# A change to a kernel

A Trainium2 kernel in raw Bass. Each change is traced through the code before it is run; then its result is given, and at the end why.

## The inputs

From the reference program:

~~~python
kernel_name = 'mk_cond_seq_d1_seqx_r4_1f72d1'
~~~

The reference program's inputs, by name, type and shape:

~~~text
x: float32 [16, 256, 288]
cond_1152: float32 [16, 288]
L0_cond_w_mod: float32 [288, 1728]
L0_cond_b_mod: float32 [1728]
L0_cond_w_qkv: float32 [288, 864]
L0_cond_b_qkv: float32 [864]
L0_cond_g_q: float32 [18]
L0_cond_g_k: float32 [18]
L0_cond_w_proj: float32 [288, 288]
L0_cond_b_proj: float32 [288]
L0_cond_w1: float32 [288, 1152]
L0_cond_b1: float32 [1152]
L0_cond_w2: float32 [1152, 288]
L0_cond_b2: float32 [288]
~~~

## The kernel

This version passes the check below. Parts that the changes do not touch are left out, as marked.

~~~python
import concourse.bass as bass
from concourse import mybir
from contextlib import ExitStack
F32 = mybir.dt.float32
F32R = mybir.dt.float32r
F16 = mybir.dt.float16
I32 = mybir.dt.int32
ALU = mybir.AluOpType
ACT = mybir.ActivationFunctionType
AX = mybir.AxisListType
BATCH, TOK, HID = 16, 256, 288
NH, HD, MLP = 16, 18, 1152
P = 128
TT = TOK // P
REST = HID - 2 * P
MT = MLP // P
QUADS = NH // 4
GROUPS = 2 * QUADS
MAXIMA = 2 * GROUPS
HALF = (3 * HID) // 2
VH = HID // 2
SLOT = 64
MROW = 3 * HD
EPS = 1e-6
RSQRT_SEED = float(0x5F3759DF)
CB = 96
CK = CB + 2
WIDE = 2 * P + CB
def cond_block_kernel(nc, x, cond, w_mod, b_mod, w_qkv, b_qkv, g_q, g_k, w_proj, b_proj, w1, b1, w2, b2, out):
    ctx = ExitStack()
    with ctx:
        def sb(name, shape, dt=F32):
            return ctx.enter_context(nc.sbuf_tensor(name, shape, dt))
        def sem(name):
            return ctx.enter_context(nc.semaphore(name))
        gates_dram = nc.dram_tensor("gates_scratch", [BATCH, 2, HID], F32).ap()
        bias_dram = nc.dram_tensor("bias_scratch", [BATCH, 2, 3 * HID], F32).ap()
# ... lines 38 to 44 left out
        w1_lo = sb("w1_lo", [P, 2, MLP], F32R)
# ... lines 46 to 75 left out
        ps_s0 = ctx.enter_context(nc.psum_tensor("ps_s0", [P, 1024], F32))
        ps_s1 = ctx.enter_context(nc.psum_tensor("ps_s1", [P, 1024], F32))
        ps_o = ctx.enter_context(nc.psum_tensor("ps_o", [P, 1024], F32))
        ps_m = ctx.enter_context(nc.psum_tensor("ps_m", [P, 1024], F32))
# ... lines 80 to 104 left out
        NEWTON = 11
        with ExitStack() as prep:
            def tmp(name, shape, dt=F32):
                return prep.enter_context(nc.sbuf_tensor(name, shape, dt))
            def tsem(name):
                return prep.enter_context(nc.semaphore(name))
# ... lines 111 to 144 left out
            SHIFT_SCALE = ((0, 1), (3, 4))
            with nc.Block() as block:
                @block.sync
                def _(sp):
                    def two_tiles(w):
                        return w[0:2 * P].rearrange("(k p) n -> p k n", p=P)
                    def last_rows(w):
                        return w[None, 2 * P:HID].broadcast_to([3, REST, w.shape[1]])
                    def load_wm(part):
                        cols = slice(part * 2 * HID, (part + 1) * 2 * HID)
                        sp.dma_start(wm[:, 0:2, cols], two_tiles(w_mod[:, cols])).then_inc(wm_in[part], 16)
                        sp.dma_start(wm[0:REST, 2, cols], w_mod[2 * P:HID, cols]).then_inc(wm_in[part], 16)
                    sp.dma_start(c_in[:, :], cond).then_inc(c_loaded, 16)
                    sp.dma_start(wm[REST:REST + 1, 2, :], b_mod.rearrange("(a n) -> a n", a=1)).then_inc(wm_in[0], 16)
                    load_wm(0)
                    sp.dma_start(wqs[:, 0:2, :], two_tiles(w_qkv)).then_inc(wq_in, 16)
# ... lines 161 to 183 left out
                def _(act):
# ... lines 185 to 189 left out
                    act.wait_ge(cT_turned, 1)
                    act.activation(e_T[:, 0:2, :], ps_m[:, 0:2 * BATCH].rearrange("p (k b) -> p k b", k=2), ACT.Exp, scale=-1.0).then_inc(silu_e, 1)
                    act.activation(e_T[0:REST, 2, :], ps_m[0:REST, 2 * BATCH:3 * BATCH], ACT.Exp, scale=-1.0).then_inc(silu_e, 1)
                    act.dma_start(b_rows[:, 0, :], b_proj.rearrange("(a n) -> a n", a=1)).then_inc(small_in, 16)
                    act.dma_start(b_rows[:, 1, :], b2.rearrange("(a n) -> a n", a=1)).then_inc(small_in, 16)
                    act.dma_start(b1_cols[:, :], b1.rearrange("(m p) -> p m", p=P), allow_slow_non_contiguous=True).then_inc(small_in, 16)
                    def keep_mod(n):
                        act.wait_ge(mod_done, n + 1)
                        act.activation(mod[:, n * HID:(n + 1) * HID], ps_s[n % 2][0:BATCH, 512 * (n // 2 % 2):512 * (n // 2 % 2) + HID],
                                       ACT.Copy).then_inc(mod_kept, 1)
                    keep_mod(0)
                    keep_mod(1)
                    act.wait_ge(w1_in, 32)
                    act.activation(w1_hi[:, 0, :], w1_raw[:, 0, :], ACT.Copy).then_inc(w1_hi_done, 1)
                    keep_mod(2)
                    act.activation(w1_hi[:, 1, :], w1_raw[:, 1, :], ACT.Copy).then_inc(w1_hi_done, 1)
                    act.activation(w1_c[0:CB, :], w1_rawc[:, :], ACT.Copy).then_inc(w1_hi_done, 1)
                    keep_mod(3)
                    act.wait_ge(wp_in, 32)
                    act.activation(wp_hi[:, :, :], wp_raw[:, 0:2, :], ACT.Copy).then_inc(wp_hi_done, 1)
                    act.activation(wp_c[0:CB, :], wp_raw[0:CB, 2, :], ACT.Copy).then_inc(wp_hi_done, 1)
                    keep_mod(4)
                    keep_mod(5)
                @block.gpsimd
                def _(pool):
# ... lines 215 to 233 left out
                    for n, (hi_done, count, dst, src, hi) in enumerate(low):
                        pool.wait_ge(hi_done, count)
                        pool.tensor_tensor(dst, src, hi.bitcast(F32), ALU.subtract).then_inc(pool_lo_done, 1)
                        pool.wait_ge(pool_lo_done, n + 1)
                @block.vector
                def _(dve):
# ... lines 240 to 244 left out
                    dve.memset(columns[CB:P, :, :], 0.0)
                    dve.memset(cT[REST:REST + 1, 2, :], 1.0).then_inc(ones_set, 1)
                    dve.wait_ge(silu_e, 2)
                    parts = ((e_T[:, 0:2, :], r_T[:, 0:2, :], ps_m[:, 0:2 * BATCH].rearrange("p (k b) -> p k b", k=2), cT[:, 0:2, :]),
# ... lines 249 to 255 left out
                    for _, inv, c_ps, dst in parts:
                        dve.tensor_tensor(dst, c_ps, inv, ALU.mult).then_inc(cT_kept, 1)
                    dve.wait_ge(g_in, 32)
                    dve.tensor_tensor(gprod[:, :], gqk[:, 0, :], gqk[:, 1, :], ALU.mult).then_inc(gains, 1)
                    dve.wait_ge(gains, 1)
                    dve.tensor_reduce(gmax[:, 0:1], gprod[:, :], AX.X, ALU.max, apply_absolute_value=True).then_inc(gains, 1)
# ... lines 262 to 266 left out
                    dve.wait_ge(gains, 5)
                    dve.tensor_scalar(gain[:, :], gprod[:, :], gmax[:, 2:3], None, ALU.mult).then_inc(gains, 1)
                    dve.wait_ge(bq_in, 16)
                    dve.tensor_reduce(bq_mean[:, :], bq_row[:, 0:2 * HID].rearrange("p (h d) -> p h d", d=HD),
# ... lines 271 to 275 left out
                    for k, rows in ((0, P), (1, P), (2, CB)):
                        dve.wait_ge(centred, 4)
                        w = wqs[0:rows, k, 0:2 * HID].rearrange("p (h d) -> p h d", d=HD)
                        dve.scalar_tensor_tensor(out=w, in0=head_mean[0:rows, k, :, None].broadcast_to([rows, 2 * NH, HD]),
                                                 scalar=-1.0 / HD, in1=w, op0=ALU.mult, op1=ALU.add).then_inc(centred, 1)
                    w = bq_row[:, 0:2 * HID].rearrange("p (h d) -> p h d", d=HD)
                    dve.scalar_tensor_tensor(out=w, in0=bq_mean[:, :, None].broadcast_to([1, 2 * NH, HD]),
                                             scalar=-1.0 / HD, in1=w, op0=ALU.mult, op1=ALU.add).then_inc(centred, 1)
                    def repeat_rest(n, chunk):
                        dve.wait_ge(mod_kept, chunk + 1)
                        last = mod[:, None, chunk * HID + 2 * P:(chunk + 1) * HID].broadcast_to([BATCH, 3, REST])
                        dve.tensor_copy(rest[:, n, :].rearrange("b (r n) -> b r n", r=3), last).then_inc(rest_kept, 1)
                    turned = ps_m[:, 64:64 + 4 * 3 * BATCH].rearrange("p (s c k b) -> p s c k b", s=2, c=2, k=3)
                    def keep_scale(s):
                        cols = columns[:, :, 3 * s:3 * s + 3].rearrange("p b k -> p k b")
                        dve.tensor_scalar_add(cols[:, 0:2, :], turned[:, s, 1, 0:2, :], 1.0).then_inc(columns_set, 1)
                        dve.tensor_scalar_add(cols[0:CB, 2, :], turned[0:CB, s, 1, 2, :], 1.0).then_inc(columns_set, 1)
                    repeat_rest(0, 1)
                    dve.wait_ge(centred, 8)
# ... lines 295 to 305 left out
                    dve.tensor_copy(shT[:, 0:2, :], turned[:, 0, 0, 0:2, :]).then_inc(shT_kept, 1)
                    dve.tensor_copy(shT[0:REST, 2, :], turned[0:REST, 0, 0, 2, :]).then_inc(shT_kept, 1)
                    keep_scale(0)
                    dve.wait_ge(wq_hi_done, 6)
                    for hi, lo, src in wq_moves:
                        dve.tensor_tensor(lo, src, hi.bitcast(F32), ALU.subtract).then_inc(split_lo, 1)
                    for dst, src in ((wq_c[2 * REST:CB, :, 0:HID], qk_c[2 * REST:CB]), (wq_c[2 * REST:CB, :, HID:HALF], v_c[2 * REST:CB])):
                        dve.tensor_tensor(dst, src, dst.bitcast(F32), ALU.subtract).then_inc(split_lo, 1)
                    dve.wait_ge(small_in, 48)
                    dve.tensor_copy(b_hi[:, :, :], b_rows[:, :, :]).then_inc(rows_hi, 1)
                    dve.wait_ge(rows_hi, 1)
                    dve.tensor_tensor(b_lo[:, :, :], b_rows[:, :, :], b_hi[:, :, :].bitcast(F32), ALU.subtract).then_inc(rows_lo, 1)
                    dve.wait_ge(brow_done, 1)
                    flat = ps_o[0:BATCH, :]
# ... lines 320 to 328 left out
                    for n, (hi, lo, src) in enumerate(pieces):
                        dve.tensor_tensor(lo, src, hi.bitcast(F32), ALU.subtract).then_inc(brow_kept, 1)
                    repeat_rest(1, 3)
                    repeat_rest(2, 4)
# ... lines 333 to 336 left out
                    dve.wait_ge(sh_split, 2)
                    dve.tensor_tensor(sh_lo[:, :, :], turned[:, 1, 0, 0:2, :], sh_hi[:, :, :].bitcast(F32), ALU.subtract).then_inc(sh_split, 1)
                    mid = slice(REST, 2 * REST)
                    dve.tensor_tensor(sh_c[mid, :], turned[mid, 1, 0, 2, :], sh_c[mid, :].bitcast(F32), ALU.subtract).then_inc(sh_split, 1)
                    dve.wait_ge(sh_split, 4)
                    dve.wait_ge(columns_set, 4)
# ... lines 343 to 353 left out
                    def modulate(n):
                        pe.wait_ge(wm_in[n // 2], 48 if n < 2 else 32)
                        if n >= 4:
                            pe.wait_ge(mod_kept, n - 3)
                        dst = ps_s[n % 2][0:BATCH, 512 * (n // 2 % 2):512 * (n // 2 % 2) + HID]
                        for k, rows in ((0, P), (1, P), (2, REST + 1)):
                            mm = pe.matmul(dst, cT[0:rows, k, :], wm[0:rows, k, n * HID:(n + 1) * HID], start=(k == 0), stop=(k == 2))
                        mm.then_inc(mod_done, 1)
                    def turn_mod(s):
                        pe.wait_ge(rest_kept, 2 * s + 1)
                        for c, chunk in enumerate(SHIFT_SCALE[s]):
                            for k, w in ((0, P), (1, P), (2, REST)):
                                src = mod[:, chunk * HID + k * P:chunk * HID + k * P + w]
                                if k == 2 and s + c > 0:
                                    src, w = rest[:, s + c - (1 - s), :], CB
                                col = 64 + ((2 * s + c) * 3 + k) * BATCH
                                mm = pe.transpose(ps_m[0:w, col:col + BATCH], src, ident[0:BATCH, 0:BATCH])
                        mm.then_inc(sh_turned, 1)
# ... lines 372 to 422 left out
        lt_hi = sb("lt_hi", [P, 2, TOK], F32R)
# ... lines 424 to 431 left out
        def place(j):
            return (2 * (j % 2) + j // 2) * TOK
        def is_last(n):
            return isinstance(n, int) and n == BATCH - 1
        def ps_up(c):
            return ps_o if is_last(c) else ps_m
        def reuse(eng, semaphore, per_sequence, n):
            if not (isinstance(n, int) and n == 0):
                eng.wait_ge(semaphore, per_sequence * n)
        def iterations(eng, body):
            def some(i):
                body(*(n if 0 <= n < BATCH else None for n in (i + 3, i + 2, i + 1, i, i - 1, i - 2)))
            for i in range(-3, 3):
                some(i)
            with eng.Fori(3, BATCH - 3) as i:
                body(i + 3, i + 2, i + 1, i, i - 1, i - 2)
            for i in range(BATCH - 3, BATCH + 2):
                some(i)
        x_t = x.rearrange("b (t p) n -> b p t n", p=P)
        out_t = out.rearrange("b (t p) n -> b p t n", p=P)
        with nc.Block() as block:
            @block.sync
            def _(sp):
                def body(l, q, a, b, c, d):
# ... lines 456 to 461 left out
                    if q is not None:
# ... lines 463 to 465 left out
                        reuse(sp, qkv_done, 2, q)
                        sp.dma_start(wq_c[CB:CK, :, :].bitcast(F32), bias_dram[q].rearrange("r (c n) -> r c n", c=2)).then_inc(bias_rows_in, 16)
                    if d is not None:
                        reuse(sp, gated2_ready, 2, d)
# ... lines 470 to 475 left out
                    if c is not None:
                        reuse(sp, lt_hi_kept, 3, c)
                        reuse(sp, lt_lo_kept, 3, c)
                        sp.dma_start(sc2[:, :], columns[:, c, 3:6]).then_inc(sc2_in, 16)
                        reuse(sp, gelu_done, MT, c)
# ... lines 481 to 498 left out
            def _(pe):
                def attend(a, b, filler):
                    def pv(g):
                        quad, kt = g // 2, g % 2
                        pe.wait_ge(exps_done, GROUPS * b + g + 1)
                        for j in range(4):
                            at = place(j)
                            mm = pe.matmul(ps_o[32 * j:32 * j + 32, quad * TOK:(quad + 1) * TOK], v[:, kt, 4 * quad + j, :],
                                           probs[:, g % 2, at:at + TOK], start=(kt == 0), stop=(kt == 1))
                        mm.then_inc(pv_done, 1)
                    filler(0)
                    pe.wait_ge(max_rows_in, 32 * (b + 1))
                    reuse(pe, gated1_ready, 2, b)
                    for g in range(GROUPS):
                        quad, kt = g // 2, g % 2
                        if g >= 2:
                            pe.wait_ge(exps_done, GROUPS * b + g - 1)
                        for j in range(4):
                            h = 4 * quad + j
                            at = SLOT * (h % 2)
                            mm = pe.matmul(ps_s[g % 2][:, place(j):place(j) + TOK], kT[at:at + MROW + 2, h // 2, kt * P:(kt + 1) * P],
                                           qT[at:at + MROW + 2, h // 2, :], start=True, stop=True)
                        mm.then_inc(scores_done, 1)
                        if g >= 1:
                            filler(g)
                        if g == 1:
                            pe.wait_ge(v_spread, 2 * (b + 1))
                            if a is not None:
                                pe.wait_ge(raw_kept, 2 * (a + 1))
                        if g >= 1:
                            pv(g - 1)
                    pv(GROUPS - 1)
                def turn(src, dst):
                    for k in range(3):
                        for t in range(TT):
                            rows = P if k < 2 else CB
                            mm = pe.transpose(dst[0:rows, k * TOK + t * P:k * TOK + (t + 1) * P], src[:, t, k * P:k * P + rows], ident[:, :])
                    return mm
                def turn_x(q, b):
                    pe.wait_ge(xhat_ready, 4 * (q + 1))
                    reuse(pe, raw_kept, 2, q)
                    if b is not None:
                        pe.wait_ge(oT_kept, 2 * (b + 1))
                    turn(xhat, ps_o).then_inc(x_turned, 1)
                def qkv(q, t, half):
                    if t == 0 and half == 0:
                        pe.wait_ge(xt_hi_kept, 3 * (q + 1))
                        pe.wait_ge(xt_lo_kept, 3 * (q + 1))
                        pe.wait_ge(bias_rows_in, 16 * (q + 1))
                    if t == 1 and half == 0:
                        pe.wait_ge(raw_kept, 2 * q + 1)
                    tok = slice(t * P, (t + 1) * P)
                    dst = ps_o[:, 512 * half:512 * half + HALF]
                    for k in range(2):
                        pe.matmul(dst, xt_hi[:, k, tok], wq_hi[:, k, half, :], start=(k == 0), stop=False)
                        pe.matmul(dst, xt_hi[:, k, tok], wq_lo[:, k, half, :], start=False, stop=False)
                        pe.matmul(dst, xt_lo[:, k, tok], wq_hi[:, k, half, :], start=False, stop=False)
                    mm = pe.matmul(dst, xt_c[0:CK, tok], wq_c[0:CK, half, :], start=False, stop=True)
                    if half == 1:
                        mm.then_inc(qkv_done, 1)
                def turn_qk(a, b, t):
                    pe.wait_ge(qk_hi_kept, 4 * a + 2 * t + 2)
                    pe.wait_ge(qk_lo_kept, 4 * a + 2 * t + 2)
                    if b is not None:
                        pe.wait_ge(exps_done, GROUPS * b + GROUPS - 1 + t)
                    dst = ps_s[t][:, :].bitcast(F16)
                    for c in range(2):
                        for j in range(NH // 2):
                            mm = pe.transpose(dst[:, c * 1024 + j * P:c * 1024 + (j + 1) * P],
                                              stack[:, t, c, 2 * j:2 * j + 2, :].rearrange("p h s -> p (h s)"), ident16[:, :])
                        mm.then_inc(qk_turned, 1)
                def maxima(a, first, last):
                    for u in range(first, last):
                        quad, qt, parity = u // 4, u // 2 % 2, u % 2
                        if u == 0:
                            pe.wait_ge(qk_kept, 4 * (a + 1))
                        if u >= 2:
# ... lines 576 to 582 left out
                def turn_max(a):
                    pe.wait_ge(max_split, 2 * (a + 1))
                    dst = ps_s1[:, :].bitcast(F16)
                    for t in range(TT):
                        mm = pe.transpose(dst[0:2 * NH, t * P:(t + 1) * P],
                                          max_parts[:, t].rearrange("p a s j -> p (a s j)"), ident16[:, :])
                    mm.then_inc(max_turned, 1)
                def turn_o_back(a, b):
                    pe.wait_ge(oT_kept, 2 * (b + 1))
                    pe.wait_ge(exps_done, GROUPS * (b + 1))
                    if a is not None:
                        pe.wait_ge(qk_kept, 4 * a + 2)
                    for t in range(TT):
                        for quad in range(QUADS):
                            mm = pe.transpose(ps_s0[:, t * 512 + quad * P:t * 512 + (quad + 1) * P],
                                              oT[:, quad * TOK + t * P:quad * TOK + (t + 1) * P], ident[:, :])
                        mm.then_inc(o_back, 1)
                def turn_o(b):
                    pe.wait_ge(o_normed, 3 * (b + 1))
                    turn(o_n, ps_s0).then_inc(o_turned, 1)
                def project(b, t):
                    if t == 0:
                        pe.wait_ge(ot_hi_kept, 2 * (b + 1))
                        pe.wait_ge(ot_lo_kept, 2 * (b + 1))
                    tok = slice(t * P, (t + 1) * P)
                    dst = ps_s0[:, 512 * t:512 * t + HID]
                    for k in range(2):
                        pe.matmul(dst, ot_hi[:, k, tok], wp_hi[:, k, :], start=(k == 0), stop=False)
                        pe.matmul(dst, ot_hi[:, k, tok], wp_lo[:, k, :], start=False, stop=False)
                        pe.matmul(dst, ot_lo[:, k, tok], wp_hi[:, k, :], start=False, stop=False)
                    pe.matmul(dst, ot_c[0:CK, tok], wp_c[0:CK, :], start=False, stop=True).then_inc(projected, 1)
                def turn_ln2(c):
                    pe.wait_ge(xhat2_ready, 4 * (c + 1))
                    if is_last(c):
                        pe.wait_ge(oT_kept, 2 * (c + 1))
                    else:
                        reuse(pe, gated2_ready, 2, c)
                    turn(xhat2, ps_up(c)).then_inc(ln2_turned, 1)
                def mlp_up(c, m):
                    if m == 0:
                        pe.wait_ge(lt_hi_kept, 3 * (c + 1))
                        pe.wait_ge(lt_lo_kept, 3 * (c + 1))
                    if m >= 2:
                        pe.wait_ge(gelu_done, MT * c + m - 1)
                    dst = ps_up(c)[:, 512 * (m % 2):512 * (m % 2) + TOK]
                    cols = slice(m * P, (m + 1) * P)
                    for k in range(2):
                        pe.matmul(dst, w1_hi[:, k, cols], lt_hi[:, k, :], start=(k == 0), stop=False)
                        pe.matmul(dst, w1_hi[:, k, cols], lt_lo[:, k, :], start=False, stop=False)
                        pe.matmul(dst, w1_lo[:, k, cols], lt_hi[:, k, :], start=False, stop=False)
                    pe.matmul(dst, w1_c[0:CB, cols], lt_c[0:CB, :], start=False, stop=True).then_inc(up_done, 1)
                def mlp_down(c, first, last):
                    if isinstance(c, int) and c == 0 and first == 0:
                        pe.wait_ge(w2_hi_done, 1)
                        pe.wait_ge(w2_lo_done, 1)
                    for n in range(first, last):
                        t, r = n // (3 * MT + 1), n % (3 * MT + 1)
                        dst = ps_m[:, 512 * (1 - t):512 * (1 - t) + HID]
                        tok = slice(t * P, (t + 1) * P)
                        if r == 0:
                            if is_last(c):
                                reuse(pe, gated2_ready, 2, c)
                            else:
                                pe.wait_ge(gelu_done, MT * c + MT - 1 + t)
                            pe.matmul(dst, ones2[:, :], w2_b[:, :], start=True, stop=False)
                            continue
                        m, part = (r - 1) // 3, (r - 1) % 3
                        if t == 0 and part == 0:
                            pe.wait_ge(g_hi_kept, MT * c + m + 1)
                        if t == 0 and part == 2:
                            pe.wait_ge(g_lo_kept, MT * c + m + 1)
                        g = g_lo if part == 2 else g_hi
                        w = w2_lo if part == 1 else w2_hi
                        mm = pe.matmul(dst, g[:, m, tok], w[:, m, :], start=False, stop=(r == 3 * MT))
                        if r == 3 * MT:
                            mm.then_inc(down_done, 1)
                def bias2_of_all():
                    for m in range(MT):
                        dst = ps_s1[:, m * BATCH:(m + 1) * BATCH]
                        cols = slice(m * P, (m + 1) * P)
                        for k in range(2):
                            pe.matmul(dst, w1_hi[:, k, cols], sh_hi[:, k, :], start=(k == 0), stop=False)
                            pe.matmul(dst, w1_hi[:, k, cols], sh_lo[:, k, :], start=False, stop=False)
                            pe.matmul(dst, w1_lo[:, k, cols], sh_hi[:, k, :], start=False, stop=False)
                        mm = pe.matmul(dst, w1_c[0:CB, cols], sh_c[:, :], start=False, stop=True)
                    mm.then_inc(bias2_done, 1)
                PIECE = 2 * (3 * MT + 1) // GROUPS
                def body(l, q, a, b, c, d):
                    Q, A, B, C, D = (n is not None for n in (q, a, b, c, d))
                    def filler(g):
                        if D:
                            mlp_down(d, g * PIECE, (g + 1) * PIECE)
                    def up(first, last):
                        if C:
                            for m in range(first, last):
                                mlp_up(c, m)
                    def max_of(first, last):
                        if A:
                            maxima(a, first, last)
                    first = isinstance(a, int) and a == 0
                    if B:
                        attend(a, b, filler)
                    else:
                        for g in range(GROUPS):
                            if C and g == 2:
                                turn_ln2(c)
                            filler(g)
                    if A:
                        turn_qk(a, b, 0)
                    if Q:
                        turn_x(q, b)
                    if A:
                        if isinstance(a, int) and a == 0:
                            pe.wait_ge(bias2_set, 1)
                        turn_qk(a, b, 1)
                    if C and B:
                        turn_ln2(c)
                    if B:
                        turn_o_back(a, b)
                    max_of(0, 2)
                    if Q:
                        qkv(q, 0, 0)
                    max_of(2, 4)
                    if Q:
                        qkv(q, 0, 1)
                    up(0, 2)
                    if B:
                        turn_o(b)
                    max_of(4, 6)
                    up(2, 3)
                    max_of(6, 8)
                    if Q and not first:
                        qkv(q, 1, 0)
                    max_of(8, 9)
                    if B:
                        project(b, 0)
                    max_of(9, 11)
                    if B:
                        project(b, 1)
                    max_of(11, 13)
                    up(3, 4)
                    max_of(13, 15)
                    up(4, 5)
                    max_of(15, 16)
                    if Q and not first:
                        qkv(q, 1, 1)
                    if A:
                        turn_max(a)
                    if Q and first:
                        qkv(q, 1, 0)
                        qkv(q, 1, 1)
                    up(5, 9)
                    if isinstance(q, int) and q == 0:
                        bias2_of_all()
                iterations(pe, body)
            @block.scalar
            def _(act):
                def exps(b, g):
                    act.wait_ge(scores_done, GROUPS * b + g + 1)
                    if g >= 2:
                        act.wait_ge(pv_done, GROUPS * b + g - 1)
                    act.activation(probs[:, g % 2, :], ps_s[g % 2][:, :], ACT.Exp, scale=score_scale[:, 0:1]).then_inc(exps_done, 1)
                def keep_oT(b, half):
                    act.wait_ge(pv_done, GROUPS * b + 4 * half + 4)
                    if half == 0:
                        reuse(act, o_back, 2, b)
                    act.activation(oT[:, half * 512:(half + 1) * 512], ps_o[:, half * 512:(half + 1) * 512], ACT.Copy).then_inc(oT_kept, 1)
                def keep_hi(n, ps, turned, scales_in, scales, hi, stacked, kept, used, used_per):
                    act.wait_ge(turned, n + 1)
                    act.wait_ge(scales_in, 16 * (n + 1))
                    reuse(act, used, used_per, n)
                    for k in range(2):
                        act.activation(hi[:, k, :], ps[:, k * TOK:(k + 1) * TOK], ACT.Copy, scale=scales[:, k:k + 1]).then_inc(kept, 1)
                    act.activation(stacked[0:CB, :], ps[0:CB, 512:512 + TOK], ACT.Copy, scale=scales[0:CB, 2:3]).then_inc(kept, 1)
                def keep_o_hi(b):
                    act.wait_ge(o_turned, b + 1)
                    reuse(act, projected, 2, b)
                    act.activation(ot_hi[:, :, :].rearrange("p k t -> p (k t)"), ps_s0[:, 0:512], ACT.Copy).then_inc(ot_hi_kept, 1)
                    act.activation(ot_c[0:CB, :], ps_s0[0:CB, 512:512 + TOK], ACT.Copy).then_inc(ot_hi_kept, 1)
                def square(a, t):
                    act.wait_ge(raw_kept, 2 * a + t + 1)
                    reuse(act, ssq_ready, 2, a)
                    act.activation(squares[:, t, :].rearrange("p (c n) -> p c n", c=2), qkv_raw[:, t, :, 0:HID], ACT.Square).then_inc(squared, 1)
                def keep_raw(q, t):
                    act.wait_ge(qkv_done, 2 * q + t + 1)
                    if t == 0:
                        reuse(act, qk_normed, 4, q)
                        reuse(act, v_spread, 2, q)
                    act.activation(qkv_raw[:, t, :, :], ps_o[:, :].rearrange("p (c n) -> p c n", c=2)[:, :, 0:HALF], ACT.Copy).then_inc(raw_kept, 1)
                def keep_qk_hi(a, t):
                    if t == 0:
                        reuse(act, qk_turned, 4, a)
                    for c, second in ((0, 2), (1, 1)):
                        act.wait_ge(qk_normed, 4 * a + 2 * t + c + 1)
                        dst = stack[:, t, c, :, 0:MROW].rearrange("p h (s d) -> p h s d", d=HD)[:, :, 0:second + 1:second, :]
                        src = qk_n[:, t, c, :].rearrange("p (h d) -> p h d", d=HD)[:, :, None, :].broadcast_to([P, NH, 2, HD])
                        act.activation(dst, src, ACT.Copy).then_inc(qk_hi_kept, 1)
                def keep_max(a):
                    act.wait_ge(max_turned, a + 1)
                    reuse(act, max_rows_in, 32, a)
                    act.activation(max_rows[:, :], ps_s1[0:2 * NH, :].bitcast(F16)[:, 0:TOK], ACT.Copy).then_inc(max_kept, 1)
                def gelu(c, m):
                    if m == 0:
                        act.wait_ge(bias2_in, 16 * (c + 1))
                        reuse(act, g_lo_kept, MT, c)
                        reuse(act, down_done, 2, c)
                    act.wait_ge(up_done, MT * c + m + 1)
                    act.activation(g_full[:, m, :], ps_up(c)[:, 512 * (m % 2):512 * (m % 2) + TOK], ACT.Gelu_apprx_tanh,
                                   bias=bias2[:, m:m + 1]).then_inc(gelu_done, 1)
                def keep_g_hi(c, m):
                    act.wait_ge(gelu_done, MT * c + m + 1)
                    act.activation(g_hi[:, m, :], g_full[:, m, :], ACT.Copy).then_inc(g_hi_kept, 1)
                def gelus(c, first, last):
                    for m in range(first, last):
                        gelu(c, m)
                        if m > first:
                            keep_g_hi(c, m - 1)
                    keep_g_hi(c, last - 1)
                def body(l, q, a, b, c, d):
                    Q, A, B, C, D = (n is not None for n in (q, a, b, c, d))
                    if isinstance(q, int) and q == 0:
                        act.wait_ge(w2_in, 16)
                        act.activation(w2_hi[:, :, :], w2_raw[:, :, :], ACT.Copy).then_inc(w2_hi_done, 1)
                    for g in range(GROUPS):
                        if B:
# ... lines 808 to 859 left out
            def _(dve):
                def moments_of(n, src_in, src_count, src, st, mo, ve, stats_sem, var_sem, eps_sem):
                    dve.wait_ge(src_in, src_count * (n + 1))
                    for t in range(TT):
                        dve.bn_stats(st[:, t, :], src[:, t, :]).then_inc(stats_sem, 1)
                    dve.wait_ge(stats_sem, 2 * (n + 1))
                    dve.memset(waited[:, :], 0.0)
                    for t in range(TT):
                        dve.bn_aggr(mo[:, t, :], st[:, t, :]).then_inc(var_sem, 1)
                    dve.wait_ge(var_sem, 2 * (n + 1))
                    dve.tensor_scalar_add(ve[:, :], mo[:, :, 1], EPS).then_inc(eps_sem, 1)
                def normalise(n, src, mo, rs, rs_ready, dst, ready, turned):
                    dve.wait_ge(rs_ready, n + 1)
                    reuse(dve, turned, 1, n)
                    for t in range(TT):
                        dve.tensor_scalar(dst[:, t, 0:2 * P], src[:, t, 0:2 * P], mo[:, t, 0:1], rs[:, t:t + 1],
                                          ALU.subtract, ALU.mult).then_inc(ready, 1)
                        dve.tensor_scalar(dst[:, t, 2 * P:WIDE].rearrange("p (r n) -> p r n", r=3),
                                          src[:, t, None, 2 * P:HID].broadcast_to([P, 3, REST]), mo[:, t, 0:1], rs[:, t:t + 1],
                                          ALU.subtract, ALU.mult).then_inc(ready, 1)
                def keep_lo(n, ps, scales, hi, lo, stacked, hi_kept, kept):
                    dve.wait_ge(hi_kept, 3 * n + 2)
                    for k in range(2):
                        dve.scalar_tensor_tensor(out=lo[:, k, :], in0=ps[:, k * TOK:(k + 1) * TOK], scalar=scales[:, k:k + 1],
                                                 in1=hi[:, k, :].bitcast(F32), op0=ALU.mult, op1=ALU.subtract).then_inc(kept, 1)
                    dve.wait_ge(hi_kept, 3 * n + 3)
                    mid = slice(REST, 2 * REST)
                    dve.scalar_tensor_tensor(out=stacked[mid, :], in0=ps[mid, 512:512 + TOK], scalar=scales[mid, 2:3],
                                             in1=stacked[mid, :].bitcast(F32), op0=ALU.mult, op1=ALU.subtract).then_inc(kept, 1)
                def keep_mlp_lo(c):
                    dve.wait_ge(sc2_in, 16 * (c + 1))
                    keep_lo(c, ps_up(c), sc2, lt_hi, lt_lo, lt_c, lt_hi_kept, lt_lo_kept)
                def keep_o_lo(b):
                    dve.wait_ge(ot_hi_kept, 2 * b + 1)
                    dve.tensor_tensor(ot_lo[:, :, :].rearrange("p k t -> p (k t)"), ps_s0[:, 0:512],
                                      ot_hi[:, :, :].rearrange("p k t -> p (k t)").bitcast(F32), ALU.subtract).then_inc(ot_lo_kept, 1)
                    dve.wait_ge(ot_hi_kept, 2 * b + 2)
                    mid = slice(REST, 2 * REST)
                    dve.tensor_tensor(ot_c[mid, :], ps_s0[mid, 512:512 + TOK], ot_c[mid, :].bitcast(F32), ALU.subtract).then_inc(ot_lo_kept, 1)
                def o_over_sum(b):
                    reuse(dve, o_turned, 1, b)
                    for t in range(TT):
                        dve.wait_ge(o_back, 2 * b + t + 1)
                        heads = ps_s0[:, t * 512:(t + 1) * 512].rearrange("p (h e) -> p h e", e=32)
                        dve.reciprocal(recip[:, t, :], heads[:, :, HD]).then_inc(recip_ready, 1)
                        dve.wait_ge(recip_ready, 2 * b + t + 1)
                        dve.tensor_tensor(o_n[:, t, 0:HID].rearrange("p (h d) -> p h d", d=HD), heads[:, :, 0:HD],
                                          recip[:, t, :, None].broadcast_to([P, NH, HD]), ALU.mult).then_inc(o_normed, 1)
                    dve.wait_ge(o_normed, 3 * b + 2)
                    dve.tensor_copy(o_n[:, :, HID:WIDE].rearrange("p t (r n) -> p t r n", r=2),
                                    o_n[:, :, None, 2 * P:HID].broadcast_to([P, TT, 2, REST])).then_inc(o_normed, 1)
                def sum_squares(a, t):
                    dve.wait_ge(squared, 2 * a + t + 1)
                    dve.tensor_reduce(ssq[:, t, :], squares[:, t, :].rearrange("p (h d) -> p h d", d=HD), AX.X, ALU.add).then_inc(ssq_ready, 1)
                def rsqrt(a):
# ... lines 915 to 917 left out
                    def link(ins):
                        ins.then_inc(newton, 1)
                        step[0] = step[0] + 1
                        dve.wait_ge(newton, step[0])
                    dve.wait_ge(ssq_ready, 2 * (a + 1))
                    link(dve.tensor_scalar(var, flat(ssq), 1.0 / HD, EPS, ALU.mult, ALU.add))
                    link(dve.tensor_scalar(r.bitcast(I32), var.bitcast(I32), -0.5, RSQRT_SEED, ALU.mult, ALU.add))
                    for _ in range(3):
                        link(dve.scalar_tensor_tensor(out=tmp, in0=r, scalar=-0.5, in1=r, op0=ALU.mult, op1=ALU.mult))
                        link(dve.tensor_tensor(tmp, tmp, var, ALU.mult))
                        link(dve.scalar_tensor_tensor(out=r, in0=tmp, scalar=1.5, in1=r, op0=ALU.add, op1=ALU.mult))
                def norm_qk(a, t):
                    if t == 0:
                        reuse(dve, qk_lo_kept, 4, a)
                        reuse(dve, qk_hi_kept, 4, a)
                    heads = lambda u: u.rearrange("p (h d) -> p h d", d=HD)
                    dve.wait_ge(factor_ready, 2 * a + t + 1)
                    dve.tensor_tensor(heads(qk_n[:, t, 0, :]), heads(qkv_raw[:, t, 0, 0:HID]), heads(q_factor[:, t, :]), ALU.mult).then_inc(qk_normed, 1)
                    dve.tensor_tensor(heads(qk_n[:, t, 1, :]), heads(qkv_raw[:, t, 1, 0:HID]),
                                      qk_r[:, t, NH:2 * NH, None].broadcast_to([P, NH, HD]), ALU.mult).then_inc(qk_normed, 1)
                def keep_qk(a, t, b):
                    if b is not None and t == 0:
                        dve.wait_ge(scores_done, GROUPS * (b + 1))
                    src = ps_s[t][:, :].bitcast(F16)
                    for c, dst in ((0, qT), (1, kT)):
                        dve.wait_ge(qk_turned, 4 * a + 2 * t + c + 1)
                        dve.tensor_copy(dst[:, :, t * P:(t + 1) * P],
                                        src[:, c * 1024:(c + 1) * 1024].rearrange("p (j n) -> p j n", n=P)).then_inc(qk_kept, 1)
                def row_max(a, first, last):
                    for u in range(first, last):
                        quad, qt, parity = u // 4, u // 2 % 2, u % 2
                        dve.wait_ge(max_scores, MAXIMA * a + u + 1)
                        dve.tensor_reduce(neg_max[:, qt, parity, 2 * quad:2 * quad + 2],
                                          ps_s1[:, 512 * parity:512 * (parity + 1)].rearrange("p (j n) -> p j n", j=2), AX.X, ALU.max,
                                          negate=True).then_inc(max_done, 1)
                def split_max(a):
                    dve.wait_ge(max_done, MAXIMA * (a + 1))
                    reuse(dve, max_turned, 1, a)
                    dve.tensor_copy(max_parts[:, :, :, 0, :], neg_max[:, :, :, :]).then_inc(max_split, 1)
                    dve.wait_ge(max_split, 2 * a + 1)
                    dve.tensor_tensor(max_parts[:, :, :, 1, :], neg_max[:, :, :, :], max_parts[:, :, :, 0, :], ALU.subtract).then_inc(max_split, 1)
                def gate(n, t, done, gate_in, src, g, dst, ready, used):
                    if t == 0:
                        dve.wait_ge(gate_in, 16 * (n + 1))
                        reuse(dve, used, 2, n)
                    dve.wait_ge(done, 2 * n + t + 1)
                    dve.tensor_tensor(dst[:, t, :], src[:, 0:HID], g[:, :], ALU.mult).then_inc(ready, 1)
                def body(l, q, a, b, c, d):
                    Q, A, B, C, D = (n is not None for n in (q, a, b, c, d))
# ... lines 967 to 982 left out
                    if D:
                        gate(d, 1, down_done, gate2_in, ps_m[:, 0:], gate2, gated2, gated2_ready, y_ready)
                    def max_of(first, last):
                        if A:
                            row_max(a, first, last)
# ... lines 988 to 1018 left out
            def _(pool):
                def power(n, ve, eps_added, rs, ready):
                    pool.wait_ge(eps_added, n + 1)
                    pool.tensor_tensor(rs[:, :], ve[:, :], neg_half[:, :], ALU.pow).then_inc(ready, 1)
                def factor(a, t):
                    if t == 0:
                        pool.wait_ge(newton, NEWTON * (a + 1))
                    pool.tensor_tensor(q_factor[:, t, :].rearrange("p (h d) -> p h d", d=HD),
                                       qk_r[:, t, 0:NH, None].broadcast_to([P, NH, HD]),
                                       gain[:, None, :].broadcast_to([P, NH, HD]), ALU.mult).then_inc(factor_ready, 1)
                def keep_qk_lo(a, t):
                    for c, lo in ((0, 1), (1, 2)):
                        pool.wait_ge(qk_hi_kept, 4 * a + 2 * t + c + 1)
                        pool.tensor_tensor(stack[:, t, c, :, lo * HD:(lo + 1) * HD],
                                           qk_n[:, t, c, :].rearrange("p (h d) -> p h d", d=HD),
                                           stack[:, t, c, :, 0:HD], ALU.subtract).then_inc(qk_lo_kept, 1)
                def spread_v(a, b):
                    if b is not None:
                        pool.wait_ge(pv_done, GROUPS * (b + 1))
                    for t in range(TT):
                        pool.wait_ge(raw_kept, 2 * a + t + 1)
                        raw_v = qkv_raw[:, t, :, HID:HALF].rearrange("p c (h d) -> p c h d", d=HD)
                        pool.tensor_tensor(v[:, t, :, 0:HD].rearrange("p (c h) d -> p c h d", c=2), raw_v,
                                           one[:, :, None, None].broadcast_to([P, 2, NH // 2, HD]), ALU.mult).then_inc(v_spread, 1)
                def add_x(b):
                    pool.wait_ge(x_b_in, 16 * (b + 1))
                    reuse(pool, x1_moved, 16, b)
                    reuse(pool, xhat2_ready, 4, b)
                    for t in range(TT):
                        pool.wait_ge(gated1_ready, 2 * b + t + 1)
                        pool.tensor_tensor(x1_new[:, t, :], x_b[:, t, :], gated1[:, t, :], ALU.add).then_inc(x1_ready, 1)
                def keep_g_lo(c, m):
                    if m == 0:
                        reuse(pool, down_done, 2, c)
                    pool.wait_ge(g_hi_kept, MT * c + m + 1)
                    pool.tensor_tensor(g_lo[:, m, :], g_full[:, m, :], g_hi[:, m, :].bitcast(F32), ALU.subtract).then_inc(g_lo_kept, 1)
                def add_x1(d):
                    pool.wait_ge(x1_moved, 16 * (d + 1))
                    reuse(pool, out_stored, 16, d)
                    for t in range(TT):
                        pool.wait_ge(gated2_ready, 2 * d + t + 1)
                        pool.tensor_tensor(y[:, t, :], x1_c[:, t, :], gated2[:, t, :], ALU.add).then_inc(y_ready, 1)
                def body(l, q, a, b, c, d):
                    Q, A, B, C, D = (n is not None for n in (q, a, b, c, d))
# ... lines 1063 to 1067 left out
                    if isinstance(q, int) and q == 0:
                        pool.wait_ge(w2_hi_done, 1)
                        pool.tensor_tensor(w2_lo[:, :, :], w2_raw[:, :, :], w2_hi[:, :, :].bitcast(F32), ALU.subtract).then_inc(w2_lo_done, 1)
                    if C and not is_last(c):
                        add_x(c)
# ... lines 1073 to 1090 left out
_INS = ['x', 'cond_1152', 'L0_cond_w_mod', 'L0_cond_b_mod', 'L0_cond_w_qkv', 'L0_cond_b_qkv', 'L0_cond_g_q',
        'L0_cond_g_k', 'L0_cond_w_proj', 'L0_cond_b_proj', 'L0_cond_w1', 'L0_cond_b1', 'L0_cond_w2', 'L0_cond_b2']
_OUT = ((BATCH, TOK, HID), 'float32')
def kernel(**inputs):
# ... lines 1095 to 1100 left out
    for name in _INS:
        a = _np.ascontiguousarray(inputs[name])
        arrays[f"in_{name}_dram"] = a
        args.append(nc.dram_tensor(f"in_{name}_dram", a.shape, _mybir.dt.from_np(a.dtype), kind="ExternalInput").ap())
    shape, dtype = _OUT
    args.append(nc.dram_tensor("out_0_dram", shape, _mybir.dt.from_np(_np.dtype(dtype)), kind="ExternalOutput").ap())
# ... lines 1107 to 1110 left out
~~~

## The check

Each version is built for the chip and then run in the instruction-level simulator with its race detector on. The run must end, and the outputs must be finite and agree with the reference within bounds. A version can fail by a data race, a semaphore race, a deadlock, NaN or inf, wrong values, a read of memory that it has not written, or a refusal by the build. The simulator fills memory that was never written with NaN and refuses most reads of bytes that still belong to an earlier tile.

## Change 1, to the kernel above

~~~diff
--- before.py
+++ after.py
@@ -519,7 +519,10 @@
                             mm = pe.matmul(ps_s[g % 2][:, place(j):place(j) + TOK], kT[at:at + MROW + 2, h // 2, kt * P:(kt + 1) * P],
                                            qT[at:at + MROW + 2, h // 2, :], start=True, stop=True)
                         mm.then_inc(scores_done, 1)
-                        if g >= 1:
+                        if g == 1:
+                            filler(1)
+                            filler(2)
+                        if g >= 3:
                             filler(g)
                         if g == 1:
                             pe.wait_ge(v_spread, 2 * (b + 1))
@@ -542,9 +545,7 @@
                     turn(xhat, ps_o).then_inc(x_turned, 1)
                 def qkv(q, t, half):
                     if t == 0 and half == 0:
-                        pe.wait_ge(xt_hi_kept, 3 * (q + 1))
-                        pe.wait_ge(xt_lo_kept, 3 * (q + 1))
-                        pe.wait_ge(bias_rows_in, 16 * (q + 1))
+                        pe.wait_ge(xt_hi_kept, 3 * q + 2)
                     if t == 1 and half == 0:
                         pe.wait_ge(raw_kept, 2 * q + 1)
                     tok = slice(t * P, (t + 1) * P)
@@ -552,6 +553,11 @@
                     for k in range(2):
                         pe.matmul(dst, xt_hi[:, k, tok], wq_hi[:, k, half, :], start=(k == 0), stop=False)
                         pe.matmul(dst, xt_hi[:, k, tok], wq_lo[:, k, half, :], start=False, stop=False)
+                    if t == 0 and half == 0:
+                        pe.wait_ge(xt_lo_kept, 3 * (q + 1))
+                        pe.wait_ge(xt_hi_kept, 3 * (q + 1))
+                        pe.wait_ge(bias_rows_in, 16 * (q + 1))
+                    for k in range(2):
                         pe.matmul(dst, xt_lo[:, k, tok], wq_hi[:, k, half, :], start=False, stop=False)
                     mm = pe.matmul(dst, xt_c[0:CK, tok], wq_c[0:CK, half, :], start=False, stop=True)
                     if half == 1:
@@ -602,13 +608,16 @@
                     turn(o_n, ps_s0).then_inc(o_turned, 1)
                 def project(b, t):
                     if t == 0:
-                        pe.wait_ge(ot_hi_kept, 2 * (b + 1))
-                        pe.wait_ge(ot_lo_kept, 2 * (b + 1))
+                        pe.wait_ge(ot_hi_kept, 2 * b + 1)
                     tok = slice(t * P, (t + 1) * P)
                     dst = ps_s0[:, 512 * t:512 * t + HID]
                     for k in range(2):
                         pe.matmul(dst, ot_hi[:, k, tok], wp_hi[:, k, :], start=(k == 0), stop=False)
                         pe.matmul(dst, ot_hi[:, k, tok], wp_lo[:, k, :], start=False, stop=False)
+                    if t == 0:
+                        pe.wait_ge(ot_lo_kept, 2 * (b + 1))
+                        pe.wait_ge(ot_hi_kept, 2 * (b + 1))
+                    for k in range(2):
                         pe.matmul(dst, ot_lo[:, k, tok], wp_hi[:, k, :], start=False, stop=False)
                     pe.matmul(dst, ot_c[0:CK, tok], wp_c[0:CK, :], start=False, stop=True).then_inc(projected, 1)
                 def turn_ln2(c):
@@ -620,16 +629,19 @@
                     turn(xhat2, ps_up(c)).then_inc(ln2_turned, 1)
                 def mlp_up(c, m):
                     if m == 0:
-                        pe.wait_ge(lt_hi_kept, 3 * (c + 1))
-                        pe.wait_ge(lt_lo_kept, 3 * (c + 1))
+                        pe.wait_ge(lt_hi_kept, 3 * c + 2)
                     if m >= 2:
                         pe.wait_ge(gelu_done, MT * c + m - 1)
                     dst = ps_up(c)[:, 512 * (m % 2):512 * (m % 2) + TOK]
                     cols = slice(m * P, (m + 1) * P)
                     for k in range(2):
                         pe.matmul(dst, w1_hi[:, k, cols], lt_hi[:, k, :], start=(k == 0), stop=False)
+                        pe.matmul(dst, w1_lo[:, k, cols], lt_hi[:, k, :], start=False, stop=False)
+                    if m == 0:
+                        pe.wait_ge(lt_lo_kept, 3 * (c + 1))
+                        pe.wait_ge(lt_hi_kept, 3 * (c + 1))
+                    for k in range(2):
                         pe.matmul(dst, w1_hi[:, k, cols], lt_lo[:, k, :], start=False, stop=False)
-                        pe.matmul(dst, w1_lo[:, k, cols], lt_hi[:, k, :], start=False, stop=False)
                     pe.matmul(dst, w1_c[0:CB, cols], lt_c[0:CB, :], start=False, stop=True).then_inc(up_done, 1)
                 def mlp_down(c, first, last):
                     if isinstance(c, int) and c == 0 and first == 0:
@@ -706,20 +718,21 @@
                     if Q:
                         qkv(q, 0, 1)
                     up(0, 2)
+                    max_of(4, 5)
                     if B:
                         turn_o(b)
-                    max_of(4, 6)
+                    max_of(5, 6)
                     up(2, 3)
                     max_of(6, 8)
                     if Q and not first:
                         qkv(q, 1, 0)
-                    max_of(8, 9)
+                    max_of(8, 10)
                     if B:
                         project(b, 0)
-                    max_of(9, 11)
+                    max_of(10, 12)
                     if B:
                         project(b, 1)
-                    max_of(11, 13)
+                    max_of(12, 13)
                     up(3, 4)
                     max_of(13, 15)
                     up(4, 5)
~~~

### Trace

1. The diff, in order.
   - `attend`: `filler(2)` moves from after scores 2 to after scores 1. Touches `ps_m`, `g_hi_kept`, `g_lo_kept`.
   - `qkv`: for t=0, half=0 the first wait becomes `xt_hi_kept >= 3q+2`; four hi-operand matmuls into `ps_o` now precede the `xt_lo_kept`, full `xt_hi_kept` and `bias_rows_in` waits.
   - `project`: for t=0 the first wait becomes `ot_hi_kept >= 2b+1`; four matmuls into `ps_s0` precede the `ot_lo_kept` wait.
   - `mlp_up`: for m=0 the first wait becomes `lt_hi_kept >= 3c+2`; four matmuls into `ps_up(c)` precede the `lt_lo_kept` wait.
   - PE `body`: maxima boundaries move: 4 before `turn_o`, 9 before `project(b,0)`, 11 before `project(b,1)`. Touches `ps_s1`, `ps_s0`.

2. `attend`. MT = 1152/128 = 9, GROUPS = 8, PIECE = 2*28/8 = 7. `filler(0)` runs n=0..6, `filler(1)` n=7..13, `filler(2)` n=14..20, `filler(3)` n=21..27, `filler(7)` n=49..55. Each n is still issued once and in ascending order, so the accumulation in `ps_m[:, 512:800]` (t=0) keeps its single `start=True` at r=0. The sum is unchanged.

3. Question: can the earlier `filler(2)` deadlock ACT, whose `exps(b, 2)` needs scores 2? The largest g_hi index in n=14..20 is m=(20-1)//3=6, so `g_hi_kept >= 9d+7`. `filler(0)`, before any scores, already waited `gelu_done >= 9d+8` (non-last d), meaning gelu 7 ran. In `gelus`, `keep_g_hi(c, m - 1)` directly follows gelu m, and a split range ends with `keep_g_hi(c, last - 1)`. So hi 6 comes before or immediately after gelu 7, if the left-out ACT body uses `gelus`. The largest g_lo index is m=5 (r=18). Pool's printed `keep_g_lo` waits only on `g_hi_kept` and earlier `down_done`; no printed Pool helper waits on scores 2 alone. For the last d there is no attend, so the other branch runs unchanged. The Pool and ACT body order is partly left out; the printed lines show no cycle.

4. Maxima moves. `row_max` reads `ps_s1`, while `turn_o` and `project` write `ps_s0`; different tensors of two banks each. The order of u stays 0..15: (0,2),(2,4),(4,5),(5,6),(6,8),(8,10),(10,12),(12,13),(13,15),(15,16). The wait line under `if u >= 2` inside `maxima` is left out. Since the u sequence is unchanged, each max bank is reused in the same order. A stall cycle would need DVE to have a `turn_o` result before row max 2, or a `project` result before row max 7 or so; the DVE body is left out, so that part stays open.

5. Matmul arithmetic in the three split functions. In `project`, k=0 hi*hi has `start=True`, then hi*lo, k=1 hi*hi, hi*lo, then the two lo*hi, then the stacked one with `stop=True`. One start, nothing dropped. `mlp_up` issues the same seven products, reordered. `qkv` does too. Rounding differs only in order of fp32 addition. As for operand readiness: `ot_hi` is written by one activation counted 2b+1; `lt_hi` and `xt_hi` k=0,1 are the first two increments, 3n+1 and 3n+2. The lo and stacked operands are read after the complete waits. Every operand is ready.

6. The destinations are a separate matter. `project(b, 0)` writes `dst = ps_s0[:, 512 * t:512 * t + HID]`, i.e. `ps_s0[:, 0:288]`, bank 0 of that tensor. What else lives there? `turn(o_n, ps_s0)` put the transposed k=0 at columns 0:256 and k=1 at 256:512, both in bank 0. Its readers are `keep_o_hi`, reading `ps_s0[:, 0:512]` and incrementing `ot_hi_kept` to 2b+1, and `keep_o_lo`:
   `dve.wait_ge(ot_hi_kept, 2 * b + 1)` then `dve.tensor_tensor(ot_lo..., ps_s0[:, 0:512], ot_hi..., ALU.subtract)` incrementing `ot_lo_kept`.
   The DVE read of bank 0 starts on exactly the count that now releases the PE.

7. Question: does another PE wait order `keep_o_lo` before the first project matmul? Before, `pe.wait_ge(ot_lo_kept, 2 * (b + 1))` did. With A present, `max_of(8, 10)` lies between and may wait on `max_done`, which could cover `keep_o_lo` depending on the left-out DVE order. Take i=15: b=15, a=16 gives None, so `max_of` is empty, and q is None. PE runs `turn_o(15)`, `up(2, 3)` for c=14, then `project(15, 0)`. `mlp_up(14, 2)` waits `gelu_done >= 9*14+1`, an ACT count for gelu 0, which waits on nothing from `keep_o_lo(15)`. Then PE waits `ot_hi_kept >= 31` and writes `ps_s0[:, 0:288]` with `start=True`. DVE waits for the same 31 and reads `ps_s0[:, 0:512]`. Nothing orders the two. The write destroys data that DVE has to subtract from, and both are in the same bank and quadrants. The Trainium skill's PSUM page says a TensorE write and a VectorE read of one bank and quadrant at once raise a collision error, and that readers mostly get wrong data.

8. `mlp_up(c, 0)`: `dst = ps_up(c)[:, 0:256]`. `keep_mlp_lo` calls `keep_lo(c, ps_up(c), sc2, ...)`, which waits `hi_kept >= 3n+2` and reads `ps[:, 0:256]` and `ps[:, 256:512]`, both bank 0. PE now waits `lt_hi_kept >= 3c+2`, the same count. Last trip c=15, i=16: A, B and Q are all None, so after `turn_ln2(15)` and the fillers for d=14, `up(0, 2)` goes straight to that wait. `ps_up(15)` is `ps_o`. The matmul writes `ps_o[:, 0:256]` while DVE reads `ps_o[:, 0:512]`. `m=1` writes bank 1, but only after m=0 has passed `lt_lo_kept`, so that one closes.

9. `qkv(q, 0, 0)` has the same shape: `turn(xhat, ps_o)` fills bank 0 of `ps_o` with k=0 and k=1, and dst is `ps_o[:, 0:432]`. The x calls of `keep_hi` and `keep_lo` are left out. If they follow the printed helpers with `ps_o`, the PE write released by `3q+2` meets the DVE read released by `3q+2`. First trip i=-2, q=0: a and b are None, so no maxima stand between `turn_x(0, None)` and `qkv(0, 0, 0)`. That would be the earliest place. Half=1 and t=1 follow the full waits and close.

10. Semaphores: the added waits are `>=` thresholds on counts raised by one engine each in order, or by the bias-row DMA at its full multiple of 16. No new clear or shared increment appears, so C has no printed support. Hazard on `wq_c` bias rows: the stacked matmul still follows `bias_rows_in`.

11. Weighing. The filler and maxima moves look sound as far as printed. The removed lo waits also protected the PSUM source from being overwritten by its own consumer's output. The x path is likely met first at q=0, though its call is unprinted; the attention output and MLP paths are printed and unordered on every schedule at the tail. Wrong values could follow too, but with the race detector on the unordered PSUM write against the DVE read should be reported first. The forecast is a data race.

Verdict before the run: it fails with a data race (chance of passing: 3 in 100).

### Result

The version failed with a data race.

~~~text
PsumBankConflict: PSUM bank conflict (core 0): PE WRITE(ps_o) and the earlier DVE READ(ps_o) both use PSUM bank 4, partitions 0-31, and nothing orders them: the earlier instruction is DVE instruction #74 and engine PE is only synchronized with DVE instructions through #72.
Prior Instruction I-4452 : DVE TensorScalarPtr out=[dt.float32r@xt_lo_set+256:[[512, 128], [1, 256]]] in=[dt.float32@ps_o_set+256:[[1024, 128], [1, 256]], dt.float32@sc1_set+1:[[3, 128], [1, 1]], dt.float32@xt_hi_set+256:[[512, 128], [1, 256]]] op0=AluOpType.mult reverse0=False op1=AluOpType.subtract reverse1=False apply_transpose=False is_tensor_scalar_addr=False is_scalar_tensor_tensor=True is_tensor_tensor_scan=False negate_second_output=False  update:S[xt_lo_kept]++1
Current Instruction I-574 :  PE Matmult wait:S[xt_hi_kept]>=2 out=[dt.float32@ps_o_set:[[1024, 128], [1, 432]]] in=[dt.float32r@wq_hi_set:[[1728, 128], [1, 432]], dt.float32r@xt_hi_set:[[512, 128], [1, 128]]] start_tensor_calc=True stop_tensor_calc=False tile_size=(128, 128) tile_position=(0, 0) 
~~~

## Trying a fix

Step 9 found it: Matmult I-574, released by `xt_hi_kept` >= 2 (q=0), writes `ps_o` bank 4 unordered with DVE #74, the k=1 read incrementing `xt_lo_kept`. PE must count both bank readers, `3 * q + 2`; `project` and `mlp_up` (steps 6, 8) need likewise.

~~~diff
--- before.py
+++ after.py
@@ -547,4 +547,5 @@
                     if t == 0 and half == 0:
                         pe.wait_ge(xt_hi_kept, 3 * q + 2)
+                        pe.wait_ge(xt_lo_kept, 3 * q + 2)
                     if t == 1 and half == 0:
                         pe.wait_ge(raw_kept, 2 * q + 1)
@@ -610,4 +611,5 @@
                     if t == 0:
                         pe.wait_ge(ot_hi_kept, 2 * b + 1)
+                        pe.wait_ge(ot_lo_kept, 2 * b + 1)
                     tok = slice(t * P, (t + 1) * P)
                     dst = ps_s0[:, 512 * t:512 * t + HID]
@@ -631,4 +633,5 @@
                     if m == 0:
                         pe.wait_ge(lt_hi_kept, 3 * c + 2)
+                        pe.wait_ge(lt_lo_kept, 3 * c + 2)
                     if m >= 2:
                         pe.wait_ge(gelu_done, MT * c + m - 1)
~~~

Each new count covers every low-part read of the bank about to be written. The remaining stacked reads start at column 512, in the other bank, and the full waits still precede their consumers and any write there. The low parts need no result of these matmuls, so the waits add no cycle. The moved maxima and `filler(2)` still meet left-out DVE and Pool orders, so a hidden deadlock is the main risk, though a small one. Chance of passing: 88 in 100.

The patched version passed the check.

The run confirms that the patched waits order the low reads of each bank (two in `qkv` and `mlp_up`, one in `project`) before the first write; the patched version was not run on a chip. It cures the fault, but the hi products no longer overlap those reads, only the stacked part and, in `qkv`, the bias rows. The lo products still sit behind the full waits, which could move to just before each stacked matmul. No run tested the `project` and `mlp_up` hunks alone.

## Why change 1 failed

The deciding rule is in the Trainium skill's PSUM page: two engines on one bank and quadrant need an order. Before the change, the full lo wait ahead of every matmul gave it. A chip can go wrong too: when the two accesses overlap, the page reports a collision error and mostly wrong reads, and the matmul can also overwrite data DVE still has to subtract from.

The trace in hindsight. Steps 6 to 9 decided it, and they hold. Step 9 had to assume the left-out x calls of `keep_hi` and `keep_lo`; the message's operands `xt_lo_set`, `ps_o_set` and `sc1_set` bear it out for the low part. The races in `project` and `mlp_up` (steps 7 and 8) were not reported by a run of their own; the patched version orders both. Steps 3 and 4 leaned on left-out bodies; the patched version keeps the early `filler(2)` and the moved maxima, and the simulator accepts them.

To carry over. When a wait is moved behind some matmuls because their operands do not need it, check whether that wait also kept the destination bank, in the quadrants written, free of another engine's reads or writes. A partial count put in its place must cover the last of those accesses, unless another wait already orders them.
